# Carry of the split node in the attention pass through a single row, deeper message prefetch in the collect pass, and batched semaphore release in the projection pass

A Trainium2 kernel in raw Bass, reviewed for correctness before it was run.

## The reference

~~~python
import numpy as np
import jax
import jax.numpy as jnp
def _softmax(x, axis=-1):
    return jax.nn.softmax(x, axis=axis)
def _gelu(x):
    return jax.nn.gelu(x, approximate=True)
def _silu(x):
    return jax.nn.silu(x)
def _sigmoid(x):
    return jax.nn.sigmoid(x)
def _layernorm(x, axis=-1, eps=1e-05):
    m = jnp.mean(x, axis=axis, keepdims=True)
    v = jnp.var(x, axis=axis, keepdims=True)
    return (x - m) / jnp.sqrt(v + eps)
def _scatter_add(tgt, idx, src, axis=0):
    return tgt.at[idx].add(src)
def _segment_sum(src, seg, n):
    return jax.ops.segment_sum(src, seg, n)
kernel_name = 'mk_gnn_preln_d2_gnn_r8_1e4cef'
def setup_inputs(seed: int=0):
    np.random.seed(seed)
    _w = jnp.asarray
    def _rec_inputs():
        import jax
        import jax.numpy as jnp
        _gk = jax.random.key(seed)
        x = -8.776e-05 + 1 * jax.random.normal(jax.random.fold_in(_gk, 1), (12500, 256), jnp.float32)
        _s = jax.random.randint(jax.random.fold_in(_gk, 2), (100000,), 0, 12500, jnp.int32)
        _d = jax.random.randint(jax.random.fold_in(_gk, 3), (100000,), 0, 12500, jnp.int32)
        _loop = jnp.arange(12500, dtype=jnp.int32)
        src = jnp.concatenate([_s, _d, _loop])
        dst = jnp.concatenate([_d, _s, _loop])
        _o = jnp.argsort(dst, stable=True)
        src = src[_o]
        dst = dst[_o]
        edge_type_16 = jax.random.randint(jax.random.fold_in(_gk, 12), (212500,), 0, 16, jnp.int32)
        edge_weight1 = jax.random.uniform(jax.random.fold_in(_gk, 13), (212500, 1), jnp.float32, 0.0, 1)
        return (x, src, dst, edge_type_16, edge_weight1)
    x, src, dst, edge_type_16, edge_weight1 = _rec_inputs()
    def _L0_gnn_setup():
        import jax, jax.numpy as jnp
        import numpy as np
        N = 2500
        E = 40000
        HID = 256
        HEADS = 8
        HD = HID // HEADS
        key = jax.random.key(seed)
        ks = jax.random.split(key, 12)
        scale = 1.0 / np.sqrt(HID).astype(np.float32)
        def lin_w(k):
            return jax.random.normal(k, (HID, HID), jnp.float32) * scale
        def lin_b(k):
            return jax.random.normal(k, (HID,), jnp.float32) * 0.01
        return {'h': jax.random.normal(ks[0], (N, HID), jnp.float32), 'Wq': lin_w(ks[1]), 'bq': lin_b(ks[2]), 'Wk': lin_w(ks[3]), 'bk': lin_b(ks[4]), 'Wv': lin_w(ks[5]), 'bv': lin_b(ks[6]), 'Wo': lin_w(ks[7]), 'bo': lin_b(ks[8]), 'rows': jax.random.randint(ks[9], (E,), 0, N), 'cols': jax.random.randint(ks[10], (E,), 0, N)}
    _L0_gnn_all = _L0_gnn_setup()
    _L0_gnn_in = {k: v for k, v in _L0_gnn_all.items() if k in ('Wq', 'bq', 'Wk', 'bk', 'Wv', 'bv', 'Wo', 'bo')}
    del _L0_gnn_all
    def _L1_gnn_setup():
        import jax, jax.numpy as jnp
        import numpy as np
        N_NODES = 6250
        N_EDGES = 100000
        NUM_RELS = 16
        FEAT = 256
        OUT = 256
        key = jax.random.key(seed)
        ks = jax.random.split(key, 7)
        h = jax.random.normal(ks[0], (N_NODES, FEAT), dtype=jnp.float32)
        norm = jax.random.uniform(ks[1], (N_EDGES, 1), dtype=jnp.float32)
        weight = jax.random.normal(ks[2], (NUM_RELS, FEAT, OUT), dtype=jnp.float32) * 0.05
        gate_weight = jax.random.normal(ks[3], (NUM_RELS, FEAT, 1), dtype=jnp.float32) * 0.05
        src = jax.random.randint(ks[4], (N_EDGES,), 0, N_NODES)
        dst = jax.random.randint(ks[5], (N_EDGES,), 0, N_NODES)
        rel_type = jax.random.randint(ks[6], (N_EDGES,), 0, NUM_RELS)
        return {'h': h, 'norm': norm, 'weight': weight, 'gate_weight': gate_weight, 'src': src, 'dst': dst, 'rel_type': rel_type}
    _L1_gnn_all = _L1_gnn_setup()
    _L1_gnn_in = {k: v for k, v in _L1_gnn_all.items() if k in ('weight', 'gate_weight')}
    del _L1_gnn_all
    return {'x': x, 'src': src, 'dst': dst, 'edge_type_16': edge_type_16, 'edge_weight1': edge_weight1, 'L0_gnn_Wq': _L0_gnn_in['Wq'], 'L0_gnn_bq': _L0_gnn_in['bq'], 'L0_gnn_Wk': _L0_gnn_in['Wk'], 'L0_gnn_bk': _L0_gnn_in['bk'], 'L0_gnn_Wv': _L0_gnn_in['Wv'], 'L0_gnn_bv': _L0_gnn_in['bv'], 'L0_gnn_Wo': _L0_gnn_in['Wo'], 'L0_gnn_bo': _L0_gnn_in['bo'], 'L1_gnn_weight': _L1_gnn_in['weight'], 'L1_gnn_gate_weight': _L1_gnn_in['gate_weight']}
def reference(x, src, dst, edge_type_16, edge_weight1, L0_gnn_Wq, L0_gnn_bq, L0_gnn_Wk, L0_gnn_bk, L0_gnn_Wv, L0_gnn_bv, L0_gnn_Wo, L0_gnn_bo, L1_gnn_weight, L1_gnn_gate_weight):
    import jax
    import jax.numpy as jnp
    def _L0_gnn_ref(h, Wq, bq, Wk, bk, Wv, bv, Wo, bo, rows, cols):
        import jax, jax.numpy as jnp
        import numpy as np
        N = 2500
        E = 40000
        HID = 256
        HEADS = 8
        HD = HID // HEADS
        n = h.shape[0]
        scaling = HD ** (-0.5)
        q = (h @ Wq + bq).reshape(n, HD, HEADS) * scaling
        k = (h @ Wk + bk).reshape(n, HD, HEADS)
        v = (h @ Wv + bv).reshape(n, HD, HEADS)
        s = jnp.einsum('edh,edh->eh', q[rows], k[cols])
        m = jax.ops.segment_max(s, rows, num_segments=n)
        e = jnp.exp(s - m[rows])
        z = jax.ops.segment_sum(e, rows, num_segments=n)
        attn = e / z[rows]
        out = jax.ops.segment_sum(attn[:, None, :] * v[cols], rows, num_segments=n)
        return out.reshape(n, -1) @ Wo + bo
    def _L1_gnn_ref(h, norm, weight, gate_weight, src, dst, rel_type):
        import jax, jax.numpy as jnp
        import numpy as np
        N_NODES = 6250
        N_EDGES = 100000
        NUM_RELS = 16
        FEAT = 256
        OUT = 256
        n_nodes = h.shape[0]
        all_msg = jnp.einsum('nf,rfo->rno', h, weight)
        msg = all_msg[rel_type, src] * norm
        all_gate = jnp.einsum('nf,rf->rn', h, gate_weight[..., 0])
        gate = jax.nn.sigmoid(all_gate[rel_type, src])[:, None]
        msg = msg * gate
        agg = jax.ops.segment_sum(msg, dst, num_segments=n_nodes)
        return jax.nn.relu(agg)
    h = jnp.maximum(_layernorm(x, axis=-1), 0.0)
    x = x + _L0_gnn_ref(h, L0_gnn_Wq, L0_gnn_bq, L0_gnn_Wk, L0_gnn_bk, L0_gnn_Wv, L0_gnn_bv, L0_gnn_Wo, L0_gnn_bo, src, dst)
    h = jnp.maximum(_layernorm(x, axis=-1), 0.0)
    x = x + _L1_gnn_ref(h, edge_weight1, L1_gnn_weight, L1_gnn_gate_weight, src, dst, edge_type_16)
    return x
_drawn_inputs = setup_inputs
def setup_inputs(seed=0):
    import zlib
    import numpy as np
    out = dict(_drawn_inputs(seed))
    spreads = {}
    factors = {'L0_gnn_bq': 64.0, 'L0_gnn_bk': 64.0, 'L0_gnn_bv': 5.826, 'L0_gnn_bo': 6.444}
    for name, (base, spread) in spreads.items():
        noise = np.random.default_rng([zlib.crc32(name.encode()), seed]).standard_normal(out[name].shape)
        drawn = base * np.exp(spread * noise) if base else spread * noise
        out[name] = jnp.asarray(drawn.astype(out[name].dtype))
    for name, factor in factors.items():
        out[name] = (out[name] * factor).astype(out[name].dtype)
    return out
~~~

## The kernel before

This version passed the check below.

Parts that the change does not touch are left out, as marked.

~~~python
import concourse.bass as bass
from concourse import mybir
from contextlib import ExitStack
F32 = mybir.dt.float32
F32R = mybir.dt.float32r
BF16 = mybir.dt.bfloat16
I32 = mybir.dt.int32
ALU = mybir.AluOpType
ACT = mybir.ActivationFunctionType
AX = mybir.AxisListType
P = 128
D = 256
C = D // P
H = 8
HD = D // H
R = 16
N = 12500
E = 212500
B = 14
PAIRS = B // 2
RING = 3
BLOCKS = -(-E // (P * B))
FULL = E // (P * B)
TAIL = E - FULL * P * B
LAST = BLOCKS - 1
LAST_B = -(-TAIL // P)
LAST_P = TAIL // LAST_B
assert LAST_P * LAST_B == TAIL
TILES = -(-N // P)
COLUMNS = BLOCKS * B
PAD_NODE = 16384
ROW = 2 * D + H
AGG = D + H
EPS = 1e-5
NEG = -3e38
TINY = 1e-30
QG = [4, 4, 4, 2]
assert LAST_B == 9
GROUP_STEPS = 11
WEIGH_STEPS = 13
ANY_SEMS = ("any_ready", "any_filled", "any_kv_in", "any_q_in", "any_max_in", "any_acc_in", "any_max_out",
            "any_written", "any_grouped", "any_weighed", "any_put", "any_exps_got", "any_msg_in", "any_total_in",
            "any_total_out", "any_grouped_c", "any_added", "any_q_taken", "any_q_out")
LIST_SEMS = ("src_in", "weight_in", "rows_in", "scratch_out", "scratch_in", "prev_in", "list_stores")
# ... lines 45 to 53 left out
def step(j, u, by=0):
    k = u + by
    return RING * (j + k // RING) + k % RING, k % RING, j + k // RING
def columns_of(i):
    return LAST_B if i == LAST else B
def groups_of(i):
# ... lines 60 to 65 left out
def build(nc, x, src, dst, etype, eweight, wq, bq, wk, bk, wv, bv, wo, bo, wrel, wgate, out):
    def dram(name, shape, dt):
        return nc.dram_tensor(name, shape, dt, kind="Internal").ap()
# ... lines 69 to 80 left out
    with ExitStack() as whole:
        def keep(name, shape, dt):
            return whole.enter_context(nc.sbuf_tensor(name, shape, dt))
        any_sems = {name: whole.enter_context(nc.semaphore(name)) for name in ANY_SEMS}
        list_sems = {name: whole.enter_context(nc.semaphore(name)) for name in LIST_SEMS}
# ... lines 86 to 108 left out
        late_in = whole.enter_context(nc.semaphore("late_in"))
# ... lines 110 to 115 left out
        messages(nc, x, agg_rows, w_o, b_o, wrel, gate_w, x1_rows, msg_rows, ident, eps)
        collect(nc, msg_rows, x1_rows, iota_row, msg_idx, weight, local, base, low_base, low_shift, out)
        collect_any(nc, any_sems, msg_rows, x1_rows, acc_rows, irregular, ident, iota_row, iota_col, msg_idx, weight, local,
                    base, out)
def project(nc, sems, x, src, dst, etype, eweight, wq, bq, wk, bk, wv, bv, hT_rows, kv_rows, run_flags, local_rows, end_rows,
            fault_rows, ident, iota_row, iota_col, eps, src_idx, msg_idx, weight, local, new_run, not_first, not_last, base,
            low_base, low_shift, is_last, carry_row, irregular, w_q, b_q, ones_row):
    with ExitStack() as ctx:
        def sb(name, shape, dt=F32):
            return ctx.enter_context(nc.sbuf_tensor(name, shape, dt))
        def ps(name, shape, dt=F32):
            return ctx.enter_context(nc.psum_tensor(name, shape, dt))
        def sem(name):
            return ctx.enter_context(nc.semaphore(name))
        w_all = sb("w_all", [P, C, 2 * D])
        w_q_in = sb("w_q_in", [P, C, D])
        w_hi = sb("wp_hi", [P, C, 2 * D], F32R)
        w_lo = sb("wp_lo", [P, C, 2 * D], F32R)
        b_q_in = sb("b_q_in", [1, D])
        b_k_in = sb("b_k_in", [P, D])
        b_kv = sb("b_kv", [P, 2 * D])
        xt = [sb(f"x_two{u}", [P, 2, D]) for u in range(3)]
        stats = sb("stats", [P, 2, 2, 6])
        mv = sb("mv", [P, 2, 2, 2])
        std = sb("std", [P, 2, 2])
        rstd = sb("rstd", [P, 2, 2])
# ... lines 142 to 197 left out
        TWOS = TILES // 2
        LISTS = 5
        TURNS = 7
        OVER = TILES * P - N
        ROUNDS = 16
        DST_LOADS = 16 * (2 + B - LAST_B)
        PLACES, MESSAGES = 1, 3
# ... lines 205 to 267 left out
        def _(pool):
# ... lines 269 to 302 left out
            pool.wait_ge(scratch_out, 48)
            pool.dma_start(fault_row[0:1, :], fault_rows.rearrange("p j -> (p j)").unsqueeze(0)).then_inc(scratch_in, 16)
            pool.wait_ge(weight_in, 32)
            pool.wait_ge(list_stores, 48)
# ... lines 307 to 420 left out
        def _(dve):
# ... lines 422 to 430 left out
            nc.vector.tensor_scalar(ident[:, :], iota_row[:, :], iota_col[:, 0:1], None,
                                    ALU.is_equal).then_inc(consts, 1)
            def moments(j):
                u = j % 2
# ... lines 435 to 441 left out
            def affine(j):
# ... lines 443 to 447 left out
                nc.vector.scalar_tensor_tensor(shift[:, u, :], mv[:, u, :, 0], -1.0, rstd[:, u, :], ALU.mult,
                                               ALU.mult).then_inc(shift_got, 1)
            def low_part(j):
                u = j % 2
# ... lines 452 to 455 left out
            def keys_values(j):
# ... lines 457 to 459 left out
                nc.vector.tensor_tensor(kv[u][:, :, :], kv_ps[u][:, :, :],
                                        b_kv[:, :].unsqueeze(1).broadcast_to([P, 2, 2 * D]), ALU.add).then_inc(kv_got, 1)
            def query_weights():
                for c in range(C):
# ... lines 464 to 479 left out
            def message_rows(half):
                cols = half_rows[half]
                nc.vector.scalar_tensor_tensor(msg_f_rows[:, cols], src_rows[:, cols], float(R), type_rows[:, cols],
                                               ALU.mult, ALU.add).then_inc(row_list_got, 1)
            def list_taken(r):
                dve.wait_ge(turn_put, r + 1)
# ... lines 486 to 497 left out
            def lists(n):
# ... lines 499 to 545 left out
                elif n == 10:
                    laid_all()
                    nc.vector.tensor_scalar(flags[:, :, :], flags[:, :, :], NEG, None, ALU.mult).then_inc(flags_got, 1)
                elif n == 11:
                    fault_marks(0)
# ... lines 551 to 620 left out
def attend(nc, hT_rows, kv_rows, run_flags, local_rows, agg_rows, ident, iota_row, iota_col, src_idx, local, new_run,
           not_first, not_last, base, is_last, carry_row, w_q, b_q, ones_row, wo, bo, wgate, w_o, b_o, gate_w, late_in):
    with ExitStack() as ctx:
        def sb(name, shape, dt=F32):
            return ctx.enter_context(nc.sbuf_tensor(name, shape, dt))
        def ps(name, shape, dt=F32):
            return ctx.enter_context(nc.psum_tensor(name, shape, dt))
        def sem(name):
            return ctx.enter_context(nc.semaphore(name))
# ... lines 630 to 638 left out
        starts = [sb(f"starts{u}", [P, H * B + 1]) for u in range(2)]
        run_fwd = sb("run_fwd", [P, H * B])
        run_max = sb("run_max", [P, H * B])
        list_flags = [sb(f"list_flags{u}", [H, 2 * P + 1]) for u in range(2)]
        list_fwd = sb("list_fwd", [H, 2, 2 * P])
        list_max = sb("list_max", [H, P, 2])
        seg_first = sb("seg_first", [P, H, B])
        seg_last = sb("seg_last", [P, H, B])
        seg_two = sb("seg_two", [P, H, B])
        seg_all = sb("seg_all", [P, H, B])
        arg = sb("arg", [P, H, B])
        drop = sb("drop", [H, 1])
        fade = sb("fade", [P, H])
        sums = [sb(f"sums{u}", [P, AGG]) for u in range(RING)]
        faded = sb("faded", [P, AGG])
        carry_hot = sb("carry_hot", [P, P])
        qe_ps = [ps(f"qe_ps{i}", [P, 4, D]) for i in range(2)]
        sum_ps = ps("sum_ps", [P, AGG])
        small_ps = ps("small_ps", [P, 512])
        q_ps = ps("q_ps", [P, D])
        list_ps = small_ps[0:H, 0:2 * P]
        back_ps = small_ps[:, 256:272].rearrange("p (j h) -> p j h", j=2)
        drop_ps = small_ps[:, 288:288 + H]
        e_ps = small_ps[:, 304:304 + H * B].rearrange("p (h t) -> p h t", h=H)
        kv_in = [[sem(f"kv_in{u}_{g}") for g in range(len(QG))] for u in range(RING)]
        hT_in = [sem(f"hT_in{u}") for u in range(2)]
        q_put, q_hi_got, q_lo_got = sem("q_put"), sem("q_hi_got"), sem("q_lo_got")
        flags_in = [sem(f"flags_in{u}") for u in range(2)]
        wide_in = [sem(f"wide_in{u}") for u in range(2)]
        agg_out = [sem(f"agg_out{u}") for u in range(RING)]
        tables_set = sem("tables_set")
        wide_got, oT_got, qe_put, prod_got = sem("wide_got"), sem("oT_got"), sem("qe_put"), sem("prod_got")
        dist_got, hot_got, starts_got = sem("dist_got"), sem("hot_got"), sem("starts_got")
        fwd_got, run_got = sem("fwd_got"), sem("run_got")
        list_put, lfwd_got, lmax_got = sem("list_put"), sem("lfwd_got"), sem("lmax_got")
        drop_got, back_put = sem("drop_got"), sem("back_put")
        segs_got, arg_got = sem("segs_got"), sem("arg_got")
        exp_got, fade_got, ev_got = sem("exp_got"), sem("fade_got"), sem("ev_got")
        agg_done, sums_got = sem("agg_done"), sem("sums_got")
        carried_got = sem("carried_got")
        block = ctx.enter_context(nc.Block())
        TABLES = 7
        @block.sync
        def _(sp):
            firsts = {}
            def store(i):
                u = i % RING
                sp.wait_ge(sums_got, i + 1)
                if i > 0:
                    sp.wait_ge(agg_out[(i - 1) % RING], 16 * ((i - 1) // RING + 1))
                sp.nop(nofuse=True)
                sp.dma_start(agg_rows[bass.ds(firsts.pop(i), P), :], sums[u][:, :]).then_inc(agg_out[u], 16)
            def loads(i):
                v = i % 2
# ... lines 693 to 702 left out
                sp.dma_start(list_flags[v][:, 0:2 * P],
                             run_flags[i:i + 1, :].broadcast_to([H, 2 * P])).then_inc(flags_in[v], 16)
            sp.wait_ge(tables_set, TABLES)
            for i in range(BLOCKS):
# ... lines 707 to 719 left out
        def _(pool):
            for i in range(BLOCKS):
# ... lines 722 to 724 left out
                for t in range(columns_of(i)):
                    pool.indirect_dma_start(
                        out=kv[u][:, t, 0:2 * D], out_offset=None, in_=kv_rows,
                        in_offset=bass.IndirectOffsetOnAxis(ap=src_idx[:, i, t:t + 1],
                                                            axis=0)).then_inc(kv_in[u][t // QG[0]], 16)
        @block.vector
        def _(dve):
# ... lines 732 to 735 left out
            nc.vector.memset(list_fwd[:, :, :], 0.0).then_inc(tables_set, 1)
            nc.vector.tensor_scalar(minus_row[:, :], iota_col[:, :], -1.0, None, ALU.mult).then_inc(tables_set, 1)
            dve.wait_ge(tables_set, TABLES)
            def product(i, g):
# ... lines 740 to 743 left out
                k = kv[u][:, sum(groups[:g]):sum(groups[:g + 1]), 0:D]
                nc.vector.tensor_tensor(k, k, qe_ps[g % 2][:, 0:groups[g], :], ALU.mult).then_inc(prod_got, 1)
            def query_low(i):
                v = i % 2
# ... lines 748 to 779 left out
            def exponents(i):
                wide = [P, H, B]
                dve.wait_ge(back_put, i + 1)
                nc.vector.tensor_tensor(seg_first[:, :, :], back_ps[:, 0, :].unsqueeze(2).broadcast_to(wide),
                                        not_first[:, i:i + 1, :].broadcast_to(wide), ALU.add).then_inc(segs_got, 1)
                nc.vector.tensor_tensor(seg_last[:, :, :], back_ps[:, 1, :].unsqueeze(2).broadcast_to(wide),
                                        not_last[:, i:i + 1, :].broadcast_to(wide), ALU.add).then_inc(segs_got, 1)
                dve.wait_ge(segs_got, 4 * i + 2)
                nc.vector.tensor_tensor(seg_two[:, :, :], seg_first[:, :, :], seg_last[:, :, :],
# ... lines 789 to 792 left out
                dve.wait_ge(segs_got, 4 * i + 4)
                nc.vector.tensor_tensor(arg[:, :, :], score[:, :, :], seg_all[:, :, :],
                                        ALU.subtract).then_inc(arg_got, 1)
            def weigh(i):
                u = i % RING
                dve.wait_ge(exp_got, i + 1)
                for part in halves_of(i):
                    rows = slice(part[0], part[-1] + 1)
                    v = kv[u][:, rows, D:2 * D].rearrange("p t (d h) -> p t d h", h=H)
                    e = e_ps[:, :, rows].rearrange("p h t -> p t h").unsqueeze(2).broadcast_to([P, len(part), HD, H])
                    nc.vector.tensor_tensor(v, v, e, ALU.mult).then_inc(ev_got, 1)
            def carry(i):
                nc.vector.tensor_scalar(carry_hot[:, :], iota_row[:, :], carry_row[:, i:i + 1], is_last[:, i - 1:i],
                                        ALU.is_equal, ALU.mult)
                dve.wait_ge(fade_got, i + 1)
                dve.wait_ge(sums_got, i)
                nc.vector.tensor_tensor(
                    faded[:, :].rearrange("p (d h) -> p d h", h=H),
                    sums[(i - 1) % RING][:, :].rearrange("p (d h) -> p d h", h=H),
                    fade[:, :].unsqueeze(1).broadcast_to([P, AGG // H, H]), ALU.mult).then_inc(carried_got, 1)
            query_low(0)
            for i in range(BLOCKS + 1):
                if i < BLOCKS:
                    product(i, 0)
                if i > 0:
                    borders(i - 1)
                if i < BLOCKS:
                    product(i, 1)
                if i < LAST:
                    query_low(i + 1)
                if i > 0:
                    exponents(i - 1)
# ... lines 825 to 834 left out
        def _(act):
# ... lines 836 to 848 left out
            def exponentials(i):
                act.wait_ge(arg_got, i + 1)
                nc.scalar.activation(fade[:, :], drop_ps, ACT.Exp).then_inc(fade_got, 1)
                nc.scalar.activation(kv[i % RING][:, :, 2 * D:ROW].rearrange("p t h -> p h t"), arg[:, :, :],
                                     ACT.Exp)
# ... lines 854 to 864 left out
            def run_starts(i):
                nc.scalar.copy(starts[i % 2][:, 0:H * B].rearrange("p (h t) -> p h t", h=H),
                               new_run[:, i:i + 1, :].broadcast_to([P, H, B])).then_inc(starts_got, 1)
            def take_sums(i):
                u = i % RING
                act.wait_ge(agg_done, i + 1)
                wait(act, agg_out[u], 16 * (i // RING))
                nc.scalar.copy(sums[u][:, :], sum_ps[:, :]).then_inc(sums_got, 1)
            act.wait_ge(tables_set, TABLES)
            turned(0)
# ... lines 875 to 889 left out
        def _(pe):
# ... lines 891 to 902 left out
            def add_tiles(i, half):
                u = i % RING
                if half == 0:
                    pe.wait_ge(hot_got, i + 1)
                pe.wait_ge(ev_got, 2 * i + half + 1)
                for t in halves_of(i)[half]:
                    last = nc.tensor.matmul(sum_ps[:, :], onehot[i % 2][:, t, :], kv[u][:, t, D:ROW], start=t == 0,
                                            stop=t == B - 1 and i == 0)
                if half == 0:
                    return
                if i > 0:
                    pe.wait_ge(carried_got, i)
                    last = nc.tensor.matmul(sum_ps[:, :], carry_hot[:, :], faded[:, :], start=False, stop=True)
                last.then_inc(agg_done, 1)
            def list_transposes(i):
                pe.wait_ge(run_got, i + 1)
                runs = run_max[:, :].rearrange("p (h t) -> p h t", h=H)
                nc.tensor.transpose(list_ps[:, 0::2], runs[:, :, 0], ident[:, :])
                nc.tensor.transpose(list_ps[:, 1::2], runs[:, :, B - 1], ident[:, :]).then_inc(list_put, 1)
            def back_transposes(i):
                pe.wait_ge(drop_got, i + 1)
                pe.nop(nofuse=True)
                nc.tensor.matmul(drop_ps, drop[:, 0:1].broadcast_to([H, P]), ident[0:H, 0:H], start=True, stop=True)
                nc.tensor.transpose(back_ps[:, 0, :], list_max[:, :, 0], ident[0:H, 0:H])
                nc.tensor.transpose(back_ps[:, 1, :], list_max[:, :, 1], ident[0:H, 0:H]).then_inc(back_put, 1)
            def queries(i):
                v = i % 2
                pe.wait_ge(hT_in[v], 16 * (i // 2 + 1))
                wait(pe, q_lo_got, i)
                for c in range(C):
                    nc.tensor.matmul(q_ps[:, :], hT_win[v][:, :, c], w_q[:, c, :], start=c == 0, stop=False)
                nc.tensor.matmul(q_ps[:, :], ones_row[:, :], b_q[:, :], start=False, stop=True).then_inc(q_put, 1)
            queries(0)
            expand_q(0, 0)
            expand_q(0, 1)
            queries(1)
            for i in range(BLOCKS + 1):
                if i < BLOCKS:
                    expand_q(i, 2)
                if i > 0:
                    back_transposes(i - 1)
                if i < LAST:
                    expand_q(i, 3)
                if i < LAST:
                    expand_q(i + 1, 0)
                if i > 0:
                    add_tiles(i - 1, 0)
                if i == LAST:
                    list_transposes(i)
                if i > 0:
                    add_tiles(i - 1, 1)
                if i < LAST:
                    list_transposes(i)
                if i < LAST:
                    expand_q(i + 1, 1)
                if i < LAST - 1:
                    queries(i + 2)
def messages(nc, x, agg_rows, w_o, b_o, wrel, gate_w, x1_rows, msg_rows, ident, eps):
    with ExitStack() as ctx:
        def sb(name, shape, dt=F32):
            return ctx.enter_context(nc.sbuf_tensor(name, shape, dt))
        def ps(name, shape, dt=F32):
            return ctx.enter_context(nc.psum_tensor(name, shape, dt))
        def sem(name):
            return ctx.enter_context(nc.semaphore(name))
        PARTS = 4
# ... lines 969 to 1011 left out
        G = R // 2
# ... lines 1013 to 1016 left out
        def _(sp):
# ... lines 1018 to 1028 left out
            def store(j, u):
# ... lines 1030 to 1038 left out
                for half in range(2):
# ... lines 1040 to 1042 left out
                    sp.nop(nofuse=True)
                    sp.dma_start(msg_view[bass.ds(row0(i), P), rels, :], msg[:, u, rels, :]).then_inc(msg_out[u], 16)
            rounds(sp, store, TILES, 2)
            for u in range(2):
# ... lines 1047 to 1049 left out
        def _(dve):
            def attention(i, j, u):
                dve.wait_ge(agg_in[u], 32 * (j + 1))
                nc.vector.tensor_scalar(inv[:, u, :], agg[:, u, D:AGG], TINY, None, ALU.max).then_inc(inv_got, 1)
                dve.wait_ge(inv_got, 3 * i + 1)
                nc.vector.reciprocal(inv[:, u, :], inv[:, u, :]).then_inc(inv_got, 1)
                dve.wait_ge(inv_got, 3 * i + 2)
                wait(dve, attT_put, i)
                nc.vector.tensor_tensor(
                    att[:, :].rearrange("p (d h) -> p d h", h=H), agg[:, u, 0:D].rearrange("p (d h) -> p d h", h=H),
                    inv[:, u, :].unsqueeze(1).broadcast_to([P, HD, H]), ALU.mult).then_inc(att_got, 1)
                wait(dve, x1_got, i)
                nc.vector.tensor_tensor(xb[:, :], xt[:, u, :], b_o[:, :], ALU.add).then_inc(inv_got, 1)
# ... lines 1063 to 1074 left out
            def affine(i):
# ... lines 1076 to 1079 left out
                nc.vector.scalar_tensor_tensor(shift[:, :], mv[:, 0:1], -1.0, rstd[:, :], ALU.mult,
                                               ALU.mult).then_inc(shift_got, 1)
            def gates_summed(i, u):
                dve.wait_ge(gate_put, i + 1)
# ... lines 1084 to 1137 left out
        def _(act):
# ... lines 1139 to 1182 left out
            def weights_high(part):
                rels = part_rels[part]
                act.wait_ge(rel_in[part], 16 * C)
                nc.scalar.copy(w_hi[:, :, rels, :], msg[:, :, rels, :]).then_inc(w_hi_got, 1)
            nc.scalar.copy(gate_hi, gate_w[:, :, :]).then_inc(w_hi_got, 1)
            attention_turned(0)
# ... lines 1189 to 1198 left out
        def _(pe):
# ... lines 1200 to 1233 left out
            def body(j, u):
                i = 2 * j + u
                i1, u1 = i + 1, 1 - u
                for g in range(G):
# ... lines 1238 to 1240 left out
                    split_products(big_ps[g % 4][:, :, :], u, lambda c: w_hi[:, c, 2 * g:2 * g + 2, :],
                                   lambda c: w_lo[:, c, 2 * g:2 * g + 2, :]).then_inc(big_put, 1)
                    if at(i, TILES - 1):
                        continue
# ... lines 1245 to 1252 left out
            attention_turned(0)
            output(0)
            hidden_turned(0)
            pe.wait_ge(w_lo_got, 1)
            gates(0, 0)
            rounds(pe, body, TILES, 2)
def collect(nc, msg_rows, x1_rows, iota_row, msg_idx, weight, local, base, low_base, low_shift, out):
    with ExitStack() as ctx:
        def sb(name, shape, dt=F32):
            return ctx.enter_context(nc.sbuf_tensor(name, shape, dt))
        def sem(name):
            return ctx.enter_context(nc.semaphore(name))
        msg = [sb(f"msg_in{u}", [P, B, D]) for u in range(RING)]
        x1 = [sb(f"x1_in{u}", [P, D]) for u in range(RING)]
        hot = [sb(f"hot{u}", [P, B, P]) for u in range(RING)]
        onward = [sb(f"onward{u}", [P, P]) for u in range(RING)]
        low_local = sb("low_local", [P, BLOCKS, B])
        below = sb("below", [P, BLOCKS])
        sums = [sb(f"sums_c{u}", [P, D]) for u in range(RING)]
        result = [sb(f"result{u}", [P, D]) for u in range(RING)]
        sum_ps = [ctx.enter_context(nc.psum_tensor(f"sum_ps_c{u}", [P, D], F32)) for u in range(RING)]
        msg_here = [sem(f"msg_here{u}") for u in range(RING)]
        x1_in = [sem(f"x1_landed{u}") for u in range(RING)]
        out_done = [sem(f"out_done{u}") for u in range(RING)]
        hot_got, onward_got = sem("hot_got_c"), sem("onward_got")
        sum_done, sums_got, result_got = sem("sum_done"), sem("sums_got_c"), sem("result_got")
        low_local_got = sem("low_local_got")
        block = ctx.enter_context(nc.Block())
        @block.sync
        def _(sp):
            def store(i, j, u):
                wait(sp, result_got, i + 1)
                sp.nop(nofuse=True)
                if not isinstance(i, int) or i > 0:
# ... lines 1287 to 1296 left out
                sp.dma_start(x1[u][:, :], x1_rows[bass.ds(first, P), :]).then_inc(x1_in[u], 16)
                if not isinstance(i, int) or i >= RING:
                    store(i - RING, j - 1, u)
            rounds(sp, body, BLOCKS, RING)
            for i in range(BLOCKS - RING, BLOCKS):
                store(i, i // RING, i % RING)
            for u in range(RING):
                sp.wait_ge(out_done[u], 16 * len(range(u, BLOCKS, RING)))
        @block.gpsimd
        def _(pool):
            def body(j, u):
                i, _, _ = step(j, u)
                wait(pool, sum_done, i - 2)
                pool.nop(nofuse=True)
                for t in range(columns_of(i)):
                    pool.indirect_dma_start(
                        out=msg[u][:, t, :], out_offset=None, in_=msg_rows,
                        in_offset=bass.IndirectOffsetOnAxis(ap=msg_idx[:, i, t:t + 1],
                                                            axis=0)).then_inc(msg_here[u], 16)
            rounds(pool, body, BLOCKS, RING)
        @block.vector
        def _(dve):
            local_flat = low_local[:, :, :].rearrange("p s b -> p (s b)")
            weight_flat = weight[:, :, :].rearrange("p s b -> p (s b)")
            def finish(i, j, u):
                wait(dve, sums_got, i + 1)
                wait(dve, x1_in[u], 16 * (j + 1))
                if not isinstance(j, int) or j > 0:
                    dve.wait_ge(out_done[u], 16 * j)
                nc.vector.scalar_tensor_tensor(result[u][:, :], sums[u][:, :], 0.0, x1[u][:, :], ALU.max,
                                               ALU.add).then_inc(result_got, 1)
            def body(j, u):
                i, _, _ = step(j, u)
                wait(dve, sum_done, i - 2)
                for t in range(columns_of(i)):
                    last = nc.vector.tensor_scalar(hot[u][:, t, :], iota_row[:, :],
# ... lines 1333 to 1335 left out
                if not (isinstance(i, int) and i == 0):
                    ip, up, jp = step(j, u, -1)
                    nc.vector.tensor_scalar(onward[u][:, :], iota_row[:, :], low_shift[:, bass.ds(i, 1)], None,
                                            ALU.is_equal).then_inc(onward_got, 1)
                    finish(ip, jp, up)
            nc.vector.tensor_tensor(below[:, :], base[:, :], low_base[:, :], ALU.subtract).then_inc(low_local_got, 1)
# ... lines 1342 to 1349 left out
        def _(act):
            def body(j, u):
                i, _, _ = step(j, u)
                act.wait_ge(sum_done, i + 1)
                wait(act, result_got, i - 2)
                nc.scalar.copy(sums[u][:, :], sum_ps[u][:, :]).then_inc(sums_got, 1)
            rounds(act, body, BLOCKS, RING)
        @block.tensor
        def _(pe):
            def body(j, u):
                i, _, _ = step(j, u)
                wait(pe, hot_got, i + 1)
                wait(pe, sums_got, i - 2)
                pe.wait_ge(msg_here[u], 16 * (B * j + columns_of(i)))
                for t in range(columns_of(i)):
                    last = nc.tensor.matmul(sum_ps[u][:, :], hot[u][:, t, :], msg[u][:, t, :], start=t == 0,
                                            stop=t == B - 1 and isinstance(i, int) and i == 0)
                if not (isinstance(i, int) and i == 0):
                    wait(pe, onward_got, i)
                    wait(pe, sums_got, i)
                    last = nc.tensor.matmul(sum_ps[u][:, :], onward[u][:, :], sums[(u - 1) % RING][:, :], start=False,
                                            stop=True)
                last.then_inc(sum_done, 1)
            rounds(pe, body, BLOCKS, RING)
def group_tiles(sb, tag):
    return {"dst_all": sb("dst_all" + tag, [P, COLUMNS]),
            "ones": sb("ones" + tag, [P, P]), "before": sb("before_it" + tag, [P, P]),
            "spare": sb("spare" + tag, [P, 1]),
# ... lines 1378 to 1382 left out
            "slot": sb("slot" + tag, [P, 1], I32)}
def group_setup(nc, g, local, base, iota_row, iota_col, ready):
    nc.vector.tensor_tensor(g["dst_all"].rearrange("p (s b) -> p s b", b=B), local[:, :, :],
                            base[:, :].unsqueeze(2).broadcast_to([P, BLOCKS, B]), ALU.add).then_inc(ready, 1)
    nc.vector.memset(g["ones"][:, :], 1.0).then_inc(ready, 1)
    nc.vector.tensor_scalar(g["before"][:, :], iota_row[:, :], iota_col[:, 0:1], None, ALU.is_lt).then_inc(ready, 1)
    nc.vector.tensor_scalar(g["spare"][:, :], iota_col[:, 0:1], float(N), None, ALU.add).then_inc(ready, 1)
def group_column(nc, dve, k, g, grouped, written, put, put_before, puts, idx, ident, spread_ps):
    wait(dve, written, 16 * k)
    dve.nop(nofuse=True)
# ... lines 1393 to 1411 left out
    nc.vector.scalar_tensor_tensor(g["offset"][:, :], g["node"][:, :], g["spare"][:, 0:1], g["leads"][:, :],
                                   ALU.subtract, ALU.mult).then_inc(grouped, 1)
    dve.wait_ge(grouped, GROUP_STEPS * k + 9)
    nc.vector.tensor_tensor(g["slot"][:, :], g["offset"][:, :], g["spare"][:, :], ALU.add).then_inc(grouped, 1)
# ... lines 1416 to 1429 left out
def attend_any(nc, sems, hT_rows, q_rows, w_q, b_q, ones_row, kv_rows, agg_rows, max_rows, irregular, ident, iota_row, iota_col, src_idx, local, base):
    with ExitStack() as ctx:
        def sb(name, shape, dt=F32):
            return ctx.enter_context(nc.sbuf_tensor(name, shape, dt))
# ... lines 1434 to 1453 left out
        spread_ps = ctx.enter_context(nc.psum_tensor("spread_ps_a", [P, P], F32))
        scores_ps = ctx.enter_context(nc.psum_tensor("scores_ps_a", [P, H, P], F32))
        sum_ps = ctx.enter_context(nc.psum_tensor("sum_ps_a", [P, AGG], F32))
        q_ps = ctx.enter_context(nc.psum_tensor("q_ps_a", [P, D], F32))
# ... lines 1458 to 1467 left out
        def _(pool):
            with pool.If(pool.value_load(irregular[0:1, 0:1], min_val=0, max_val=1) > 0):
# ... lines 1470 to 1480 left out
                def body(k):
# ... lines 1482 to 1491 left out
                    pool.indirect_dma_start(out=max_rows, out_offset=bass.IndirectOffsetOnAxis(ap=g["slot"][:, 0:1],
                                            axis=0), in_=new_max[:, :], in_offset=None).then_inc(max_out, 16)
                    pool.wait_ge(max_out, 16 * k + 16)
                    pool.nop(nofuse=True)
                    pool.indirect_dma_start(out=agg_rows, out_offset=bass.IndirectOffsetOnAxis(ap=g["slot"][:, 0:1],
                                            axis=0), in_=acc[:, :], in_offset=None).then_inc(written, 16)
                columns(pool, body)
                pool.wait_ge(written, 16 * COLUMNS)
            pool.nop(nofuse=True)
        @block.vector
        def _(dve):
            with dve.If(dve.value_load(irregular[0:1, 0:1], min_val=0, max_val=1) > 0):
# ... lines 1504 to 1512 left out
                def body(k):
                    group_column(nc, dve, k, g, grouped, written, put, TILES, 3, src_idx, ident, spread_ps)
                    dve.wait_ge(q_in, 16 * (TILES + k) + 16)
                    dve.wait_ge(kv_in, 16 * k + 16)
                    nc.vector.tensor_tensor(prod[:, :], qf[:, :], kv[:, 0:D], ALU.mult).then_inc(weighed, 1)
                    dve.wait_ge(weighed, WEIGH_STEPS * k + 1)
                    nc.vector.tensor_reduce(score[:, :], prod[:, :].rearrange("p (h d) -> p h d", h=H), AX.X,
# ... lines 1520 to 1543 left out
                    nc.vector.tensor_tensor(vals[:, 0:D].rearrange("p (d h) -> p d h", h=H),
                                            kv[:, D:2 * D].rearrange("p (d h) -> p d h", h=H),
                                            exps[:, 1, :].unsqueeze(1).broadcast_to([P, HD, H]), ALU.mult
                                            ).then_inc(weighed, 1)
                    nc.vector.tensor_copy(vals[:, D:AGG], exps[:, 1, :]).then_inc(weighed, 1)
                    dve.wait_ge(acc_in, 16 * k + 16)
                    nc.vector.tensor_tensor(acc[:, :].rearrange("p (d h) -> p d h", h=H),
# ... lines 1551 to 1554 left out
                    dve.wait_ge(put, TILES + 3 * k + 3)
                    nc.vector.tensor_tensor(acc[:, :], acc[:, :], sum_ps[:, :], ALU.add).then_inc(weighed, 1)
                columns(dve, body)
            dve.nop(nofuse=True)
# ... lines 1559 to 1567 left out
        def _(pe):
            with pe.If(pe.value_load(irregular[0:1, 0:1], min_val=0, max_val=1) > 0):
                pe.wait_ge(ready, 6)
                with pe.Fori(0, TILES) as i:
                    pe.wait_ge(q_in, 16 * i + 16)
                    pe.nop(nofuse=True)
                    for c in range(C):
                        nc.tensor.matmul(q_ps[:, :], hT[:, :, c], w_q[:, c, :], start=c == 0, stop=False)
                    nc.tensor.matmul(q_ps[:, :], ones_row[:, :], b_q[:, :], start=False, stop=True).then_inc(put, 1)
                def body(k):
                    pe.wait_ge(grouped, GROUP_STEPS * k + 3)
# ... lines 1579 to 1591 left out
def collect_any(nc, sems, msg_rows, x1_rows, acc_rows, irregular, ident, iota_row, iota_col, msg_idx, weight, local, base,
                out):
    with ExitStack() as ctx:
        def sb(name, shape, dt=F32):
            return ctx.enter_context(nc.sbuf_tensor(name, shape, dt))
# ... lines 1597 to 1605 left out
        spread_ps = ctx.enter_context(nc.psum_tensor("spread_ps_c", [P, P], F32))
        sum_ps = ctx.enter_context(nc.psum_tensor("sum_ps_any", [P, D], F32))
# ... lines 1608 to 1615 left out
        def _(pool):
            with pool.If(pool.value_load(irregular[0:1, 0:1], min_val=0, max_val=1) > 0):
                pool.wait_ge(ready, 6 + 5)
                fill(pool, acc_rows, D, blank, filled, 2)
                def body(k):
# ... lines 1621 to 1629 left out
                    pool.indirect_dma_start(out=acc_rows, out_offset=bass.IndirectOffsetOnAxis(ap=g["slot"][:, 0:1],
                                            axis=0), in_=acc[:, :], in_offset=None).then_inc(written, 16)
                columns(pool, body)
                pool.wait_ge(written, 16 * COLUMNS)
                def finish(i):
                    wait(pool, written, 16 * (COLUMNS + i))
                    pool.nop(nofuse=True)
                    pool.dma_start(acc[:, :], acc_rows[bass.ds(row0(i), P), :]).then_inc(acc_in, 16)
                    pool.dma_start(x1[:, :], x1_rows[bass.ds(row0(i), P), :]).then_inc(msg_in, 16)
                    pool.wait_ge(added, 2 * COLUMNS + i + 1)
                    pool.nop(nofuse=True)
# ... lines 1641 to 1648 left out
        def _(dve):
            with dve.If(dve.value_load(irregular[0:1, 0:1], min_val=0, max_val=1) > 0):
# ... lines 1651 to 1654 left out
                def body(k):
                    group_column(nc, dve, k, g, grouped, written, put, put_before, 2, msg_idx, ident, spread_ps)
                    dve.wait_ge(msg_in, 16 * k + 16)
                    nc.vector.tensor_scalar(scaled[:, :], msg[:, :], weight_flat[:, bass.ds(k, 1)], None, ALU.mult
                                            ).then_inc(added, 1)
# ... lines 1660 to 1684 left out
def kernel(**inputs):
# ... lines 1686 to 1694 left out
    args = [nc.dram_tensor("in_" + name, arrays[name].shape, mybir.dt.from_np(arrays[name].dtype),
                           kind="ExternalInput").ap() for name in names]
    out = nc.dram_tensor("out_rows", [N, D], F32, kind="ExternalOutput").ap()
# ... lines 1698 to 1701 left out
~~~

## The change

In `attend`, the partial sum of a node that continues into the next block is now pulled out as one row. PE multiplies `is_last` with the previous block's `sums`, DVE scales the resulting row by a one-row `fade`, and a contraction over one partition adds it back into `sum_ps`. In `collect`, gathered messages get six buffers instead of three, so the Pool queue can run further ahead of PE. In `project`, all semaphores made by its `sem(name)` are allocated directly and are cleared and freed together at the end, followed by one barrier.

~~~diff
--- before.py
+++ after.py
@@ -18,8 +18,9 @@
 E = 212500
 B = 14
 PAIRS = B // 2
 RING = 3
+DEEP = 6
 BLOCKS = -(-E // (P * B))
 FULL = E // (P * B)
 TAIL = E - FULL * P * B
 LAST = BLOCKS - 1
@@ -124,10 +125,13 @@
         def sb(name, shape, dt=F32):
             return ctx.enter_context(nc.sbuf_tensor(name, shape, dt))
         def ps(name, shape, dt=F32):
             return ctx.enter_context(nc.psum_tensor(name, shape, dt))
+        sems_here = []
+        ctx.callback(lambda: (nc.clear_and_free_semaphores(sems_here), nc.all_engine_barrier()))
         def sem(name):
-            return ctx.enter_context(nc.semaphore(name))
+            sems_here.append(nc.alloc_semaphore(name))
+            return sems_here[-1]
         w_all = sb("w_all", [P, C, 2 * D])
         w_q_in = sb("w_q_in", [P, C, D])
         w_hi = sb("wp_hi", [P, C, 2 * D], F32R)
         w_lo = sb("wp_lo", [P, C, 2 * D], F32R)
@@ -647,19 +651,20 @@
         seg_two = sb("seg_two", [P, H, B])
         seg_all = sb("seg_all", [P, H, B])
         arg = sb("arg", [P, H, B])
         drop = sb("drop", [H, 1])
-        fade = sb("fade", [P, H])
+        fade = sb("fade", [1, H])
         sums = [sb(f"sums{u}", [P, AGG]) for u in range(RING)]
-        faded = sb("faded", [P, AGG])
-        carry_hot = sb("carry_hot", [P, P])
+        carried = sb("carried", [1, AGG])
+        carry_hot = sb("carry_hot", [1, P])
         qe_ps = [ps(f"qe_ps{i}", [P, 4, D]) for i in range(2)]
         sum_ps = ps("sum_ps", [P, AGG])
         small_ps = ps("small_ps", [P, 512])
+        carry_ps = ps("carry_ps", [1, AGG])
         q_ps = ps("q_ps", [P, D])
         list_ps = small_ps[0:H, 0:2 * P]
         back_ps = small_ps[:, 256:272].rearrange("p (j h) -> p j h", j=2)
-        drop_ps = small_ps[:, 288:288 + H]
+        drop_ps = small_ps[0:1, 288:288 + H]
         e_ps = small_ps[:, 304:304 + H * B].rearrange("p (h t) -> p h t", h=H)
         kv_in = [[sem(f"kv_in{u}_{g}") for g in range(len(QG))] for u in range(RING)]
         hT_in = [sem(f"hT_in{u}") for u in range(2)]
         q_put, q_hi_got, q_lo_got = sem("q_put"), sem("q_hi_got"), sem("q_lo_got")
@@ -674,9 +679,9 @@
         drop_got, back_put = sem("drop_got"), sem("back_put")
         segs_got, arg_got = sem("segs_got"), sem("arg_got")
         exp_got, fade_got, ev_got = sem("exp_got"), sem("fade_got"), sem("ev_got")
         agg_done, sums_got = sem("agg_done"), sem("sums_got")
-        carried_got = sem("carried_got")
+        carry_put, carried_got = sem("carry_put"), sem("carried_got")
         block = ctx.enter_context(nc.Block())
         TABLES = 7
         @block.sync
         def _(sp):
@@ -801,16 +806,15 @@
                     v = kv[u][:, rows, D:2 * D].rearrange("p t (d h) -> p t d h", h=H)
                     e = e_ps[:, :, rows].rearrange("p h t -> p t h").unsqueeze(2).broadcast_to([P, len(part), HD, H])
                     nc.vector.tensor_tensor(v, v, e, ALU.mult).then_inc(ev_got, 1)
             def carry(i):
-                nc.vector.tensor_scalar(carry_hot[:, :], iota_row[:, :], carry_row[:, i:i + 1], is_last[:, i - 1:i],
-                                        ALU.is_equal, ALU.mult)
+                nc.vector.tensor_scalar(carry_hot[0:1, :], iota_row[0:1, :], carry_row[0:1, i:i + 1], None,
+                                        ALU.is_equal)
                 dve.wait_ge(fade_got, i + 1)
-                dve.wait_ge(sums_got, i)
+                dve.wait_ge(carry_put, i)
                 nc.vector.tensor_tensor(
-                    faded[:, :].rearrange("p (d h) -> p d h", h=H),
-                    sums[(i - 1) % RING][:, :].rearrange("p (d h) -> p d h", h=H),
-                    fade[:, :].unsqueeze(1).broadcast_to([P, AGG // H, H]), ALU.mult).then_inc(carried_got, 1)
+                    carried[:, :].rearrange("o (d h) -> o d h", h=H), carry_ps[:, :].rearrange("o (d h) -> o d h", h=H),
+                    fade[:, :].unsqueeze(1).broadcast_to([1, AGG // H, H]), ALU.mult).then_inc(carried_got, 1)
             query_low(0)
             for i in range(BLOCKS + 1):
                 if i < BLOCKS:
                     product(i, 0)
@@ -911,19 +915,23 @@
                 if half == 0:
                     return
                 if i > 0:
                     pe.wait_ge(carried_got, i)
-                    last = nc.tensor.matmul(sum_ps[:, :], carry_hot[:, :], faded[:, :], start=False, stop=True)
+                    last = nc.tensor.matmul(sum_ps[:, :], carry_hot[0:1, :], carried[0:1, :], start=False, stop=True)
                 last.then_inc(agg_done, 1)
+            def take_carry(i):
+                pe.wait_ge(sums_got, i + 1)
+                nc.tensor.matmul(carry_ps[:, :], is_last[:, i:i + 1], sums[i % RING][:, :], start=True,
+                                 stop=True).then_inc(carry_put, 1)
             def list_transposes(i):
                 pe.wait_ge(run_got, i + 1)
                 runs = run_max[:, :].rearrange("p (h t) -> p h t", h=H)
                 nc.tensor.transpose(list_ps[:, 0::2], runs[:, :, 0], ident[:, :])
                 nc.tensor.transpose(list_ps[:, 1::2], runs[:, :, B - 1], ident[:, :]).then_inc(list_put, 1)
             def back_transposes(i):
                 pe.wait_ge(drop_got, i + 1)
                 pe.nop(nofuse=True)
-                nc.tensor.matmul(drop_ps, drop[:, 0:1].broadcast_to([H, P]), ident[0:H, 0:H], start=True, stop=True)
+                nc.tensor.transpose(drop_ps, drop[:, :], ident[0:H, 0:H])
                 nc.tensor.transpose(back_ps[:, 0, :], list_max[:, :, 0], ident[0:H, 0:H])
                 nc.tensor.transpose(back_ps[:, 1, :], list_max[:, :, 1], ident[0:H, 0:H]).then_inc(back_put, 1)
             def queries(i):
                 v = i % 2
@@ -942,8 +950,10 @@
                 if i > 0:
                     back_transposes(i - 1)
                 if i < LAST:
                     expand_q(i, 3)
+                if i > 1:
+                    take_carry(i - 2)
                 if i < LAST:
                     expand_q(i + 1, 0)
                 if i > 0:
                     add_tiles(i - 1, 0)
@@ -1261,18 +1271,18 @@
         def sb(name, shape, dt=F32):
             return ctx.enter_context(nc.sbuf_tensor(name, shape, dt))
         def sem(name):
             return ctx.enter_context(nc.semaphore(name))
-        msg = [sb(f"msg_in{u}", [P, B, D]) for u in range(RING)]
+        msg = [sb(f"msg_in{u}", [P, B, D]) for u in range(DEEP)]
         x1 = [sb(f"x1_in{u}", [P, D]) for u in range(RING)]
         hot = [sb(f"hot{u}", [P, B, P]) for u in range(RING)]
         onward = [sb(f"onward{u}", [P, P]) for u in range(RING)]
         low_local = sb("low_local", [P, BLOCKS, B])
         below = sb("below", [P, BLOCKS])
         sums = [sb(f"sums_c{u}", [P, D]) for u in range(RING)]
         result = [sb(f"result{u}", [P, D]) for u in range(RING)]
         sum_ps = [ctx.enter_context(nc.psum_tensor(f"sum_ps_c{u}", [P, D], F32)) for u in range(RING)]
-        msg_here = [sem(f"msg_here{u}") for u in range(RING)]
+        msg_here = [sem(f"msg_here{u}") for u in range(DEEP)]
         x1_in = [sem(f"x1_landed{u}") for u in range(RING)]
         out_done = [sem(f"out_done{u}") for u in range(RING)]
         hot_got, onward_got = sem("hot_got_c"), sem("onward_got")
         sum_done, sums_got, result_got = sem("sum_done"), sem("sums_got_c"), sem("result_got")
@@ -1305,15 +1315,15 @@
         @block.gpsimd
         def _(pool):
             def body(j, u):
                 i, _, _ = step(j, u)
-                wait(pool, sum_done, i - 2)
+                wait(pool, sum_done, i - DEEP + 1)
                 pool.nop(nofuse=True)
                 for t in range(columns_of(i)):
                     pool.indirect_dma_start(
-                        out=msg[u][:, t, :], out_offset=None, in_=msg_rows,
+                        out=msg[i % DEEP][:, t, :], out_offset=None, in_=msg_rows,
                         in_offset=bass.IndirectOffsetOnAxis(ap=msg_idx[:, i, t:t + 1],
-                                                            axis=0)).then_inc(msg_here[u], 16)
+                                                            axis=0)).then_inc(msg_here[i % DEEP], 16)
             rounds(pool, body, BLOCKS, RING)
         @block.vector
         def _(dve):
             local_flat = low_local[:, :, :].rearrange("p s b -> p (s b)")
@@ -1359,11 +1369,11 @@
             def body(j, u):
                 i, _, _ = step(j, u)
                 wait(pe, hot_got, i + 1)
                 wait(pe, sums_got, i - 2)
-                pe.wait_ge(msg_here[u], 16 * (B * j + columns_of(i)))
+                pe.wait_ge(msg_here[i % DEEP], 16 * (B * (i // DEEP) + columns_of(i)))
                 for t in range(columns_of(i)):
-                    last = nc.tensor.matmul(sum_ps[u][:, :], hot[u][:, t, :], msg[u][:, t, :], start=t == 0,
+                    last = nc.tensor.matmul(sum_ps[u][:, :], hot[u][:, t, :], msg[i % DEEP][:, t, :], start=t == 0,
                                             stop=t == B - 1 and isinstance(i, int) and i == 0)
                 if not (isinstance(i, int) and i == 0):
                     wait(pe, onward_got, i)
                     wait(pe, sums_got, i)
~~~

## The check

The check is the build for the chip, then a run in the instruction-level simulator with its race detector on. The run must end, and the outputs must be finite and agree with the reference within bounds. The ways it can end:

A. it passes
B. a data race: two accesses to the same memory (SBUF, PSUM or DRAM) that nothing orders, a PSUM bank conflict among them
C. a semaphore race: a wait that different increments can meet, or an increment or clear that is not ordered with a wait and can change what the wait sees
D. deadlock or hang: instructions wait on each other for ever, whether the build finds the cycle, the simulator stops, or the run times out
E. NaN or inf turns up in an output or on the way
F. wrong values: finite, but they differ from the reference by more than the check allows
G. a read of memory that was never written or still holds another tile's data, or an access out of bounds
H. the build refuses the kernel: no space, an operand or instruction that the hardware rules do not allow, or a check of the builder such as low-precision accumulation
I. the chip stops the program with an error

## The review, before the run

**Carry algebra.** The old form summed `carry_hot[p,m] * sums[p] * fade[p]`, with `is_last[:, i-1]` as the mask. The new form computes `is_last^T @ sums`, multiplies by `fade` and places the result with `carry_hot[0:1, :]`. The two agree if `carry_row` is the same on every partition. Its definition is not shown, but the name and the separate per-partition `low_shift` point that way. `drop_ps` needs only row 0 now. The transpose of `[H, 1]` into `[1, H]` has matching shapes and has the same form as the `list_max` transposes.

**`carry_put` counts.** `take_carry(i - 2)` runs for i = 2..119, which gives 118 increments. `carry(i)` runs for 1..118 and waits `carry_put >= i`. The i-th increment belongs to block i-1, which is the right predecessor.

**`carry_ps`.** PE rewrites it one trip later. By then `add_tiles` has passed `pe.wait_ge(carried_got, i)`, so DVE has finished reading. Safe.

**`sums`.** `take_carry` waits `sums_got >= i + 1`. ACT reuses the slot at block i+3 only after `agg_done >= i + 4`, which PE raises after that read. Safe.

**`carry_hot`, `carried`, `fade`.** DVE rewrites `carry_hot` after `exponents(i)` has waited for `back_put`. PE issues that transpose after the previous carry matmul. `carried` also sits behind `carry_put`. `fade` is rewritten only after a later `arg_got`, which DVE raises after its read. The dropped DVE wait on `sums_got` survives transitively through PE.

**Deadlock.** PE now stops at `take_carry(i-2)` until ACT has copied block i-2. That copy needs `add_tiles(i-2, 1)`, issued in the previous PE trip. `back_transposes(i-1)` and `expand_q(i, 3)` precede the stop, so ACT's exponentials and DVE's products of this trip can proceed. A cycle would need ACT to wait, before that copy, for a later PE step such as `queries(i+2)`. ACT's loop is not shown, but DVE's `query_low(i + 1)` suggests ACT handles i+1 in that trip.

**PSUM.** `qe_ps` takes 4 banks; `sum_ps`, `small_ps`, `carry_ps` and `q_ps` take one each. The total is 8 of 8, so it fits exactly. `carry_ps` shares its bank with nothing. The drop transpose touches one quadrant, where the old matmul touched four.

**Collect ring.** Pool waits `sum_done >= i - 5` before filling slot `i % 6`, so block i-6 has been consumed. PE waits `16 * (B * (i // DEEP) + columns_of(i))`. For i = 118, slot 4 has had 19 full uses plus 9 columns, and the count matches. `hot`, `sums` and `result` keep their ring of three with unchanged waits.

**SBUF.** `msg` grows from 43,008 to 86,016 bytes per partition. The collect tiles total about 125 KB. With roughly 57 KB kept throughout, this stays below the approximately 208 KiB that the Trainium skill's "SBUF — State Buffer" page gives as usable.

**List index.** `msg[i % DEEP]` needs a Python integer. The `isinstance(i, int)` tests recall a dynamic loop. However, the unguarded `i == LAST` in `columns_of` and the bare `msg_idx[:, i, t:t + 1]` fit a `rounds` that unrolls. If `rounds` were dynamic, this would fail at build.

**Semaphore release.** The callback is registered first, so it runs last, after the block has joined and the tiles are freed. It clears, then runs `all_engine_barrier()`, so `attend` cannot increment a reused semaphore before the clear. The clear depends on the block's exit ordering every engine, and the handover of SBUF data between phases appears to depend on the same thing. DMA increments must have been awaited, a need the old release very likely had too.

The least trusted place is this release in `project`, together with the unseen `rounds`.

A 77%, B 4%, C 6%, D 3%, E 1%, F 3%, G 1%, H 5%, I 0%

Forecast: A

## The result

The version passed the check.

## An earlier try

An earlier version of this change failed with a semaphore race:

~~~text
SemaphoreRace: SP (I-3321) waits for semaphore $151 tables_set >= 7 but is not ordered after Pool (I-3316) (cleared it to 0), which can make it false again: on hardware the wait may pass before that, after it, or never.
~~~

From that version to this one:

~~~diff
--- before.py
+++ after.py
@@ -121,19 +121,19 @@
 def project(nc, sems, x, src, dst, etype, eweight, wq, bq, wk, bk, wv, bv, hT_rows, kv_rows, run_flags, local_rows, end_rows,
             fault_rows, ident, iota_row, iota_col, eps, src_idx, msg_idx, weight, local, new_run, not_first, not_last, base,
             low_base, low_shift, is_last, carry_row, irregular, w_q, b_q, ones_row):
     with ExitStack() as ctx:
         def sb(name, shape, dt=F32):
             return ctx.enter_context(nc.sbuf_tensor(name, shape, dt))
         def ps(name, shape, dt=F32):
             return ctx.enter_context(nc.psum_tensor(name, shape, dt))
         sems_here = []
-        ctx.callback(lambda: nc.clear_and_free_semaphores(sems_here))
+        ctx.callback(lambda: (nc.clear_and_free_semaphores(sems_here), nc.all_engine_barrier()))
         def sem(name):
             sems_here.append(nc.alloc_semaphore(name))
             return sems_here[-1]
         w_all = sb("w_all", [P, C, 2 * D])
         w_q_in = sb("w_q_in", [P, C, D])
         w_hi = sb("wp_hi", [P, C, 2 * D], F32R)
         w_lo = sb("wp_lo", [P, C, 2 * D], F32R)
         b_q_in = sb("b_q_in", [1, D])
         b_k_in = sb("b_k_in", [P, D])
~~~

## Which parts matter

Each of these was run through the same check:

- the change without its part at lines 1309 to 1365 (from `wait(pool, sum_done, i - 2)`) of the kernel before: passed the check

## Why

**Semaphore release in `project`.** An earlier try decides this place. It differed from the passing version by one expression: its callback ran `nc.clear_and_free_semaphores(sems_here)` alone. It failed with a wait by SP for "tables_set >= 7" that was "not ordered after Pool (I-3316) (cleared it to 0)".

`tables_set` belongs to `attend`, so `attend` had been handed a semaphore, $151, that the release clears. The message names Pool as the engine that cleared it. SP's first printed instruction in `attend` is `sp.wait_ge(tables_set, TABLES)`, and nothing held SP until Pool had cleared. The wait could meet an old value. A clear that came late could also wipe new increments, so the wait might never pass.

The passing line is `ctx.callback(lambda: (nc.clear_and_free_semaphores(sems_here), nc.all_engine_barrier()))`. A tuple is evaluated left to right, so Pool reaches the barrier after its clear and every other engine meets it there. The callback is registered before any `sb(...)` or block in that stack, so it runs last. Swapping the two calls would put the barrier before the clear and should bring the race back (not run).

**Carry handover.** In trip i, PE issues `take_carry(i - 2)` before `add_tiles(i - 1, 1)`.
- `add_tiles(i - 1, 1)` waits for `carried_got >= i - 1`. DVE's `carry(i - 1)` raises it after `dve.wait_ge(carry_put, i)`, which for that call means `carry_put >= i - 1`.
- `take_carry(i - 2)` is the (i-1)th increment and stands earlier on PE, so no cycle closes there. Placed after `add_tiles(i - 1, 1)`, it would make PE and DVE wait for each other (not run).
- The next write of `carry_ps` comes one trip later, after PE has passed that `carried_got` wait, so DVE has finished reading.
- The `sums` slot read by `take_carry(k)` is rewritten only after `agg_done >= k + 4`, which PE raises in trip k + 4. The read is in trip k + 2.

**One-row shapes.** `drop_ps` is now `small_ps[0:1, 288:288 + H]`. It is filled by a transpose of `drop` and feeds a `fade` of the same shape. DVE's product takes one PSUM input, `carry_ps`, and one SBUF input. The arithmetic needs row 0 of `carry_row` to hold the right target. Its definition is left out, but the outputs agreed with the reference.

**PSUM space.** The two `qe_ps` tensors are 4 KiB per partition each, so four banks. `sum_ps`, `small_ps`, `carry_ps` and `q_ps` each fit in one bank. That is eight of eight at one tensor per bank. The allocator's rule is not shown, but the build accepted the layout.

**Collect ring.** Pool fills slot `i % DEEP` after `wait(pool, sum_done, i - DEEP + 1)`, that is, once block i - 6 has been consumed. A wait for `i - DEEP` would allow one block too many and race with PE's reads (not run).

PE's count uses `i // DEEP`. For block 118, slot 4 has 19 full uses and 9 columns, so the wait is 16 × 275 = 4400. Leaving `B * j` there would ask 448 of slot 3 at block 3. Only 224 could arrive, because the second filling, for block 9, needs block 3 finished (not run).

The run without this part, with the old three-slot use, also passed. The rest of the change does not depend on the deeper ring, and the pass of the full version found no fault in the ring itself.

**Not settled.** The printed code does not show how the block's exit orders every engine before the clear, nor where DVE calls `carry`. The passes imply that both are right. What time the change saves is not shown either.

## On a chip

The deeper ring lets up to 6 × 14 = 84 gathers be outstanding on the Pool queue where the old one allowed 42. The Trainium skill's page "Debugging Trainium Hangs" lists too many descriptors for the SBUF carveout on that queue as a cause of hangs. Whether this kernel comes near that limit on a chip, and whether the ring gains any time, rests on nothing shown.

## The review in hindsight

The forecast was right, and the deciding step was "It clears, then runs `all_engine_barrier()`". The review also named this release as the least trusted place, and the earlier try shows that the barrier was exactly what the release needed.

One gap is real. The review drew only the conclusion that "`attend` cannot increment a reused semaphore before the clear". The failure without the barrier was reported as a wait on SP that was not ordered after the clear. A wait can meet a stale count with no new increment involved. SP's `sp.wait_ge(tables_set, TABLES)` at the head of `attend` shows this other half.

The carry and ring counts were worked with numbers and held. The SBUF figure of "roughly 57 KB kept throughout" was an estimate that the printed code does not confirm. The build shows that the tiles fit.

## What to carry to other kernels

When semaphores are cleared and freed for reuse, check that every engine is ordered after the clear before its first wait or increment on the next owner, not only the engine that clears. An engine barrier placed after the clear did this here, and the same code without it was a semaphore race. When a ring is deepened, change the slot index, the producer's wait and the consumer's cumulative count together, and work the last, shorter block out with numbers.
